# A change to a kernel

A Trainium2 kernel in raw Bass. Each change is traced through the code before it is run; then its result is given, and at the end why.

## The inputs

From the reference program:

~~~python
kernel_name = 'mk_early_fusion_d1_tok_img768_r4_eb64e7'
~~~

The reference program's inputs, by name, type and shape:

~~~text
x: float32 [32, 3, 64, 64]
txt: float32 [32, 128, 192]
L0_tok_ln_gamma: float32 [3840]
L0_tok_ln_beta: float32 [3840]
L0_tok_W: float32 [3840, 192]
L0_tok_b: float32 [192]
L0_attn_W_Q: float32 [12, 192, 64]
L0_attn_W_K: float32 [12, 192, 64]
L0_attn_W_V: float32 [12, 192, 64]
L0_attn_W_O: float32 [768, 192]
L0_ffn_Wr: float32 [192, 8]
L0_ffn_w1: float32 [8, 192, 768]
L0_ffn_b1: float32 [8, 768]
L0_ffn_w2: float32 [8, 768, 192]
L0_ffn_b2: float32 [8, 192]
~~~

## The kernel

This version passes the check below. Parts that the changes do not touch are left out, as marked.

~~~python
from contextlib import ExitStack
import concourse.bass as bass
from concourse import mybir
F32 = mybir.dt.float32
F16 = mybir.dt.float16
BF16 = mybir.dt.bfloat16
I32 = mybir.dt.int32
U32 = mybir.dt.uint32
ALU = mybir.AluOpType
ACT = mybir.ActivationFunctionType
X = mybir.AxisListType.X
P = 128
EPS = 1e-5
D = 192
NI, IT, TT = 32, 16, 128
SEQ = IT + TT
TOK = NI * SEQ
H, DH = 12, 64
HD = H * DH
NE, FF = 8, 768
CAP = int(TOK / NE * 1.5)
WC, EC, TC, ROW = D, D + 2, D + 3, D + 4
XP = 18
WS = 64.0
QS = 8.0
RS = 1024.0
NPAIR_A = 2
NPAIR = NPAIR_A + NI // 2
UNITS = 8
KB = [[(0, 0, 128)], [(128, 0, 64), (0, 64, 64)], [(64, 0, 128)]]
BLK = [P] * (CAP // P) + ([CAP % P] if CAP % P else [])
NB = len(BLK)
FB = CAP // P
HALF = CAP // 2
def head_of(pos):
    g, r = divmod(pos, 3)
    return 6 * (g // 2) + g % 2 + 2 * r
def build(nc, x, txt, gam, bet, wemb, bemb, wq, wk, wv, wo, wr, w1, b1, w2, b2, out):
    himg_d = nc.dram_tensor("himg_d", (NI * IT, D), F32, kind="Internal").ap()
    vimg_d = nc.dram_tensor("vimg_d", (NI * IT, 2, HD), F16, kind="Internal").ap()
    xg_d = nc.dram_tensor("xg_d", (NE * CAP, ROW), I32, kind="Internal").ap()
    with ExitStack() as ctx:
        def sb(name, shape, dt, c=ctx):
            return c.enter_context(nc.sbuf_tensor(name, shape, dt))
        def sem(name):
            return ctx.enter_context(nc.semaphore(name))
        def ps(name, shape, dt):
            return ctx.enter_context(nc.psum_tensor(name, shape, dt))
        ident = sb("ident", [P, P], F16)
# ... lines 50 to 52 left out
        tri = sb("tri", [P, P], F16)
        ones = sb("ones", [P, P], F16)
        rowmask = sb("rowmask", [P, 8, P], F16)
# ... lines 56 to 72 left out
        ops = ps("ops", [P, 512], F32)
        po = ps("po", [P, 512], F32)
        poh = po[:, :].bitcast(F16)
# ... lines 76 to 123 left out
        def load192(eng, dst, src, s):
            n = 0
            for b, parts in enumerate(KB):
                for r, p0, k in parts:
                    eng.dma_start(dst(b, p0, k), src(r, k)).then_inc(s, 16)
                    n += 1
            return n
        SPLITS = [(0, 0), (1, 1), (2, 0), (3, 1)]
        LDW = [16 * 6, 16 * 12, 16 * 6, 16 * (12 + 4)]
        def split_hi(a, n, what, place):
            a.wait_ge(ld_w[n], LDW[n])
            if what < 3:
                a.activation(wqkvh[:, what, 0:HD], stage[:, place, 0:HD], ACT.Copy, scale=QS)
                a.activation(wqkvh[:, what, HD:3 * HD], stage[:, place, HD:3 * HD], ACT.Copy, scale=WS).then_inc(sp_hi, 1)
            else:
                a.activation(wrh[:, :, :], wr32[:, :, :], ACT.Copy, scale=RS)
                a.activation(woh[:, :, :], stage[:, place, 0:6 * D].rearrange("p (c n) -> p c n", n=D),
                             ACT.Copy, scale=WS).then_inc(sp_hi, 1)
        def split_lo(v, n, what, place):
            v.wait_ge(ld_w[n], LDW[n])
            v.wait_ge(sp_hi, n + 1)
            if what < 2:
                v.scalar_tensor_tensor(wqkvl[:, what, 0:HD], stage[:, place, 0:HD], QS, wqkvh[:, what, 0:HD],
                                       ALU.mult, ALU.subtract)
                v.scalar_tensor_tensor(wqkvl[:, what, HD:3 * HD], stage[:, place, HD:3 * HD], WS,
                                       wqkvh[:, what, HD:3 * HD], ALU.mult, ALU.subtract).then_inc(sp_lo, 1)
            elif what == 3:
                v.scalar_tensor_tensor(wrl[:, :, :], wr32[:, 0:2, :], RS, wrh[:, 0:2, :], ALU.mult, ALU.subtract)
                v.scalar_tensor_tensor(wol[:, :, :], stage[:, place, 0:6 * D].rearrange("p (c n) -> p c n", n=D), WS,
                                       woh[:, :, :], ALU.mult, ALU.subtract).then_inc(sp_lo, 1)
        def evac_t(eng, w, odd):
            for q in range(odd, 8, 2):
                n = min(8, 60 - 8 * q)
                eng.wait_ge(e_tp, 8 * w + q + 1)
                if w and q == odd:
                    eng.wait_ge(e_ps, w)
                dst = tte[:, 8 * q:8 * q + n, :]
                src = ptp[odd][:, 0:n * P].rearrange("p (n q) -> p n q", n=n)
                if odd:
                    eng.tensor_copy(dst, src).then_inc(e_td, 1)
                else:
                    eng.activation(dst, src, ACT.Copy).then_inc(e_ta, 1)
        OFF = [(1, 1), (1, 0), (1, 2), (0, 1), (2, 1)]
        with nc.Block() as block:
# ... lines 168 to 211 left out
            def _(g):
                g.memset(ident[:, :], 0.0).then_inc(c_set, 1)
                g.memset(identb[:, :], 0.0).then_inc(c_set, 1)
                g.memset(maskt[:, :, :], 0.0).then_inc(c_set, 1)
                g.memset(maski[:, :, :], 0.0).then_inc(c_set, 1)
                g.memset(tri[:, :], 1.0).then_inc(c_set, 1)
                g.memset(ones[:, :], 1.0).then_inc(c_set, 1)
                g.memset(rowmask[:, :, :], 1.0).then_inc(c_set, 1)
                g.memset(seli[:, :], 1.0).then_inc(c_set, 1)
                g.memset(zrow[:, :, :], 0).then_inc(c_set, 1)
# ... lines 222 to 237 left out
                g.iota(iota8[:, :], pattern=[[1, NE]], base=0, channel_multiplier=0,
                       allow_small_or_imprecise_dtypes=True).then_inc(c_set, 1)
                g.iota(zid, pattern=[[P, NB], [1, 1]], base=TOK, channel_multiplier=1).then_inc(c_set, 1)
                g.wait_ge(c_set, 21)
# ... lines 242 to 262 left out
                for w in range(4):
                    g.wait_ge(e_nx, w + 1)
                    g.wait_ge(e_hi, w + 1)
                    if w >= 2:
                        g.wait_ge(e_tp, 8 * (w - 1))
                    g.tensor_tensor(nxl[:, w % 2], nx[:, :, :, :].rearrange("p s r c -> p s (r c)"), nxh[:, w % 2], ALU.subtract).then_inc(e_lo, 1)
                g.wait_ge(pref, 16 * (2 * NE + 2))
            @block.scalar
            def _(a):
                for n, (what, place) in enumerate(SPLITS[:2]):
                    split_hi(a, n, what, place)
                for h in range(2):
                    a.wait_ge(e_wg, 2 + h)
                    a.activation(weh[:, 15 * h:15 * h + 15, :], wg[:, 15 * h:15 * h + 15, :], ACT.Copy).then_inc(e_wh, 1)
                for w in range(4):
                    a.wait_ge(e_nx, w + 1)
                    if w >= 2:
                        a.wait_ge(e_tp, 8 * (w - 1))
                    a.activation(nxh[:, w % 2], nx[:, :, :, :].rearrange("p s r c -> p s (r c)"), ACT.Copy).then_inc(e_hi, 1)
                    if w >= 1:
                        evac_t(a, w - 1, 0)
# ... lines 284 to 287 left out
            def _(v):
# ... lines 289 to 308 left out
                for h in range(2):
                    v.wait_ge(e_wh, h + 1)
                    v.tensor_tensor(wel[:, 15 * h:15 * h + 15, :], wg[:, 15 * h:15 * h + 15, :],
                                    weh[:, 15 * h:15 * h + 15, :], ALU.subtract).then_inc(e_wl, 1)
                v.wait_ge(e_beta, 1)
                v.tensor_tensor(cb[:, :], po[:, 0:D], bb[:, :], ALU.add).then_inc(ec, 1)
                v.wait_ge(e_beta, 2)
                v.tensor_copy(b1t[:, :], pj[0][:, 0:NE * 6])
                v.wait_ge(e_rs, 1)
                def window(w):
                    if w:
                        v.wait_ge(e_lo, w)
                        v.wait_ge(e_hi, w)
                    rows = pad[:, :, :, 16 * w:16 * w + 16].rearrange("p c r w -> p (c r) w")
                    shifted = bass.AP(tensor=rows.tensor, offset=rows.offset, ap=[rows.ap[0], [1, 3], rows.ap[1], rows.ap[2]])
                    v.tensor_scalar(nx[:, :, :, :], shifted, emv[:, w, 0:1], ers[:, w:w + 1],
                                    ALU.subtract, ALU.mult).then_inc(e_nx, 1)
                window(0)
                window(1)
                for w in range(4):
# ... lines 329 to 334 left out
                    v.wait_ge(ec, 13)
                    v.scalar_tensor_tensor(him[:, w, :], ops[:, 0:D], 1.0 / WS, cb[:, :], ALU.mult, ALU.add).then_inc(e_him, 1)
            @block.tensor
            def _(pe):
# ... lines 339 to 377 left out
        att = ExitStack()
# ... lines 379 to 383 left out
        xn = sb("xn", [P, 2, D], F32, att)
        x16 = sb("x16", [P, 2, 2, 2 * D], F16, att)
# ... lines 386 to 400 left out
        at = sb("at", [P, 2, 2, 6, P], F16, att)
# ... lines 402 to 412 left out
        sm = sb("sm", [P, 8], F32, att)
        pk = sb("pk", [P, 2, 2], F32, att)
        ix = sb("ix", [P, 2, 2], F32, att)
        oh = sb("oh", [P, 2, 2, NE], F32, att)
        ma = sb("ma", [P, 4, NE], F16, att)
        mb = sb("mb", [P, 4, NE], F16, att)
        c4 = sb("c4", [P, 4 * NE], F32, att)
        pos = sb("pos", [P, 2, NE], F32, att)
        ohp = sb("ohp", [P, 2, 2, NE], F32, att)
        pk2 = sb("pk2", [P, 2, 2], F32, att)
        sl = sb("sl", [P, 2, 2], F32, att)
        ov = sb("ov", [P, 2, 2], F32, att)
        sli = sb("sli", [P, 2, 2], I32, att)
# ... lines 426 to 431 left out
        mimg = sb("mimg", [P, 4, NE], F16, att)
        ipre = sb("ipre", [P, NI * NE], F32, att)
        cimg = sb("cimg", [P, 4, NE], F32, att)
# ... lines 435 to 447 left out
        S = {n: sem(n) for n in names}
        def isb(p):
            return not isinstance(p, int) or p >= NPAIR_A
        def wait(eng, name, v):
            if isinstance(v, int) and v <= 0:
                return
            eng.wait_ge(S[name], v)
            if eng is nc.sync and not isinstance(v, int):
                fixed(eng)
        def fixed(eng):
            eng.nop(nofuse=True)
        class Chain:
            def __init__(self, name):
                self.name, self.n = name, 0
            def done(self, ins):
                ins.then_inc(S[self.name], 1)
                self.n = self.n + 1
                return ins
            def here(self, eng):
                eng.wait_ge(S[self.name], self.n)
        SLOTS = 11
        LAG_T, LAG_V = 2, 3
        def unit(u):
            return u // 4, u % 4
        def step_pe(pe, s, par, pre, pro, attn, post, place):
# ... lines 473 to 493 left out
            def transpose_x(p):
                wait(pe, "x16r", p + 1)
                wait(pe, "pjl", 10 * pp + 9)
                for j in range(2):
                    for b in range(3):
                        mm = pe.transpose(pjh[0][:, (3 * j + b) * P:(3 * j + b + 1) * P],
                                          x16[:, apar, j, b * P:(b + 1) * P], ident[:, :])
                mm.then_inc(S["xtp"], 1)
            for k in range(SLOTS):
# ... lines 503 to 533 left out
                        pe.transpose(bank[:, r * P:(r + 1) * P], ph[:, u % 2, r, :], ident[:, :])
                        mm = pe.transpose(bank[:, (3 + r) * P:(4 + r) * P], pl[:, u % 2, r, :], ident[:, :])
                    if isb(pa):
                        mm = pe.transpose(bank[:, 6 * P:7 * P], pi[:, u % 2, :, :, :].rearrange("p r t c -> p (r t c)"),
                                          ident[:, :])
                    mm.then_inc(S["ptd"], 1)
                if post:
                    post_pe(pe, k, pq, 1 - apar)
                if attn and LAG_V <= k:
                    u = k - LAG_V
                    j, g = unit(u)
                    wait(pe, "ptv" if u % 2 else "pta", 4 * pa + u // 2 + 1)
                    if u % 2 == 0:
                        wait(pe, "ond", 4 * pa + u // 2)
                    if u == 0 and isb(pa):
                        wait(pe, "vil", 16 * 12 * (pa - 1))
                    z = u % 2 * 192
                    if isb(pa):
                        for w in range(2):
                            mm = pe.matmul(ops[:, z:z + 192], pt[:, u % 2, 6, :],
                                           vi[:, apar, j, w, g, :, :].rearrange("p r d -> p (r d)"), start=w == 0, stop=False)
# ... lines 555 to 561 left out
                                       stop=st or r == 2)
                    mm.then_inc(S["pvd"], 1)
        TERMS = [(0, 0, 0), (0, 1, 1), (0, 2, 2), (1, 0, 0), (1, 1, 1)]
        def post_pe(pe, k, p, par):
            if k < 4:
                j, z = divmod(k, 2)
                wait(pe, *(("cpd", p) if k == 0 else ("ate", 4 * p + k)))
                wait(pe, "asl", 4 * p + 2 * j + 2)
                for c in range(6):
                    mm = pe.transpose(poh[:, c * P:(c + 1) * P], a16[:, par, j, z, c * P:(c + 1) * P], ident[:, :])
                mm.then_inc(S["atp"], 1)
            if k == 4:
                wait(pe, "ate", 4 * p + 4)
                for j in range(2):
                    n = 0
                    for c in range(6):
                        for z, w in ((0, woh), (0, wol), (1, woh)):
                            mm = pe.matmul(po[:, j * D:(j + 1) * D], at[:, j, z, c, :], w[:, c, :], start=n == 0, stop=n == 17)
                            n += 1
                mm.then_inc(S["wod"], 1)
            if k == 7:
                wait(pe, "h1d", p + 1)
                wait(pe, "l2l", p + 1)
                for j in range(2):
                    for b in range(3):
                        mm = pe.transpose(poh[:, (3 * j + b) * P:(3 * j + b + 1) * P], x2_of(p)[:, j, b * P:(b + 1) * P], ident[:, :])
                mm.then_inc(S["x2p"], 1)
            if k == 8:
                wait(pe, "x2e", p + 1)
                for j in range(2):
                    for n, (w, b, e) in enumerate(TERMS):
                        mm = pe.matmul(po[:, j * NE:(j + 1) * NE], x2t[:, e, j * P:(j + 1) * P], (wrh, wrl)[w][:, b, :],
                                       start=n == 0, stop=n == 4)
                mm.then_inc(S["rtd"], 1)
            if k == 10:
                wait(pe, "mhd", p + 1)
                if isb(p):
                    pe.matmul(po[:, 0:32], tri[:, :], ma[:, :, :].rearrange("p a e -> p (a e)"), start=True, stop=False)
                    mm = pe.matmul(po[:, 0:32], ones[:, :], mb[:, :, :].rearrange("p a e -> p (a e)"), start=False, stop=True)
                elif p == 0:
                    mm = pe.matmul(po[:, 0:NE], ident[:, :], mimg[:, 0, :], start=True, stop=True)
                else:
                    im = mimg[:, :, :].rearrange("p t e -> p (t e)")
                    pe.matmul(po[:, 0:32], tri[:, :], im, start=True, stop=True)
                    for q in range(8):
                        mm = pe.matmul(po[:, 32 * (q + 1):32 * (q + 2)], rowmask[:, q, :], im, start=True, stop=True)
                mm.then_inc(S["cud"], 1)
        def step_dve(v, ch, s, par, pre, pro, attn, post, place):
            pp, pa, pq, pr = s, s - 1, s - 2, s - 3
            apar = 1 - par
            def norm(b):
                j, hb = divmod(b, 2)
                wait(v, "pvd", 8 * pa + 2 * b + 2)
                wait(v, "exd", 8 * pa + 2 * b + 2)
                wait(v, "asl", 4 * pa + b - 1)
                wait(v, "ond", 4 * pa + b)
                v.reciprocal(ri[:, :], rs[:, j, 2 * hb:2 * hb + 2, :].rearrange("p g r -> p (g r)")).then_inc(S["rid"], 1)
                wait(v, "rid", 4 * pa + b + 1)
                v.tensor_tensor(a32[:, b % 2, :, :], ops[:, 0:384].rearrange("p (h d) -> p h d", h=6),
                                ri[:, :].unsqueeze(2).broadcast_to((P, 6, DH)), ALU.mult).then_inc(S["ond"], 1)
            for k in range(SLOTS + 1):
                if attn and k < UNITS:
# ... lines 624 to 626 left out
                    v.tensor_reduce(nm[:, k % 2, :], sps[k % 2][:, 0:3 * SEQ].rearrange("p (r c) -> p r c", r=3)[:, :, lo:SEQ],
                                    X, ALU.max, negate=True).then_inc(S["mxd"], 1)
                if attn and 1 <= k <= UNITS:
                    u = k - 1
                    wait(v, "exd", 8 * pa + u + 1)
                    wait(v, "ptd", 8 * pa + u - 1)
                    v.tensor_copy(ph[:, u % 2, :, :], p32[:, u % 2, :, IT:SEQ]).then_inc(S["phd"], 1)
                    if isb(pa):
                        v.tensor_copy(pi[:, u % 2, 0:3, 0, :], p32[:, u % 2, :, 0:IT]).then_inc(S["phi"], 1)
                if attn and k >= 5 and k % 2 == 1:
                    norm((k - 5) // 2)
                if place and k == 0:
                    place_dve(v, ch, pr)
                if pro and k < 10:
                    n = k
                    wait(v, "pjh", 10 * pp + n + 1)
                    bank = pj[k % 2]
                    if k < 6:
                        v.scalar_tensor_tensor(qk[:, par, 1, n, :, :, IT:SEQ], bank[:, :].rearrange("p (t j c) -> p t j c", t=2, j=2),
                                               1.0 / WS, qk[:, par, 0, n, :, :, IT:SEQ], ALU.mult, ALU.subtract).then_inc(S["pjl"], 1)
                    else:
                        j, hf = divmod(k - 6, 2)
                        v.scalar_tensor_tensor(v16[:, par, j, 1, hf * 384:(hf + 1) * 384], bank[:, 0:384], 1.0 / WS,
                                               v16[:, par, j, 0, hf * 384:(hf + 1) * 384], ALU.mult, ALU.subtract).then_inc(S["pjl"], 1)
                if attn and LAG_T <= k < LAG_T + UNITS and k % 2 == 1:
                    u = k - LAG_T
# ... lines 653 to 661 left out
                    ch.here(v)
                    fixed(v)
                    for j in range(2):
                        v.bn_aggr(mv[:, j, :], bst[:, j, :]).then_inc(S["stat"], 1)
                if pre and k == 4:
                    scaled(v, hin[:, (par + 1) % 2], mv, rstd, xn, s + 1, "rst", "x16r", "xna")
                if post and k < SLOTS:
                    post_dve(v, ch, k, pq)
        def evac_pt(f, pa, u):
            n = 7 if isb(pa) else 6
            return f(pt[:, u % 2, 0:n, :], ptp[u % 2][:, 0:n * P].rearrange("p (n c) -> p n c", n=n))
        def post_dve(v, ch, k, p):
            B = isb(p)
            if k == 4:
                wait(v, "wod", p + 1)
                wait(v, "hres_ld", 16 * (p + 1))
                wait(v, "outd", 32 * p)
                wait(v, "l2n", 2 * p)
                v.scalar_tensor_tensor(h1[:, :, :], po[:, 0:2 * D].rearrange("p (j n) -> p j n", j=2), 1.0 / WS, hres[:, p_par(p), :, :],
                                       ALU.mult, ALU.add).then_inc(S["h1d"], 1)
                wait(v, "h1d", p + 1)
                for j in range(2):
                    ch.done(v.bn_stats(bst2[:, j, :], h1[:, j, :]))
                ch.here(v)
                fixed(v)
                for j in range(2):
                    v.bn_aggr(mv2[:, j, :], bst2[:, j, :]).then_inc(S["st2"], 1)
            if k == 5:
                scaled(v, h1, mv2, rstd2, xn2, p, "l2r", "l2l", "l2n")
            if k == 8:
                wait(v, "rtd", p + 1)
                wait(v, "erd", p)
                ch.done(v.tensor_scalar(lg[:, :, :], po[:, 0:2 * NE].rearrange("p (j e) -> p j e", j=2), 1.0 / RS, None, ALU.mult))
                ch.here(v)
                fixed(v)
                for j in range(2):
# ... lines 698 to 700 left out
                for j in range(2):
                    ch.done(v.max_index(mi[:, j, :], mx[:, j, :], lg[:, j, :]))
                v.tensor_tensor(dl[:, :, :], mx[:, :, :], mx[:, :, 0:1].broadcast_to((P, 2, 8)), ALU.subtract).then_inc(S["dld"], 1)
                ch.here(v)
                t0 = 2 * p if not B else None
# ... lines 706 to 712 left out
                if B:
                    wait(v, "cud", p)
                    ch.done(v.tensor_tensor(ma[:, 0:2, :], oht[:, :, 0, :], oht[:, :, 1, :], ALU.add))
                    ch.here(v)
                    ch.done(v.tensor_copy(mb[:, 1:3, :], ma[:, 0:1, :].broadcast_to((P, 2, NE))))
                    v.tensor_tensor(mb[:, 3, :], ma[:, 0, :], ma[:, 1, :], ALU.add).then_inc(S["mhd"], 1)
                    ch.here(v)
                else:
                    v.tensor_tensor(mimg[:, t0:t0 + 2, :], oht[:, :, 0, :], oht[:, :, 1, :], ALU.add).then_inc(S["mhd"], 1)
            if k == 9:
                wait(v, "erd", p + 1)
                ch.done(v.tensor_reduce(sm[:, 0:2], exr[:, :, :], X, ALU.add))
                ch.here(v)
                ch.done(v.reciprocal(sm[:, 2:4], sm[:, 0:2]))
                ch.here(v)
                ch.done(v.tensor_tensor(pk[:, :, :], exr[:, :, 0:2], sm[:, 2:4].unsqueeze(2).broadcast_to((P, 2, 2)), ALU.mult))
# ... lines 729 to 736 left out
                ch.done(v.tensor_tensor(r_[:, :, WC:WC + 2].bitcast(F32), pk[:, :, :], sm[:, 6:8].unsqueeze(2).broadcast_to((P, 2, 2)), ALU.mult))
                ch.done(v.tensor_copy(r_[:, :, EC].bitcast(F32), (ix[:, :, 0] if B else iximg[:, 2 * p:2 * p + 2, 0])))
                if B:
                    ch.done(v.tensor_copy(r_[:, :, TC], tid[:, :]))
                    ch.here(v)
                    ch.done(v.tensor_scalar(tid[:, :], tid[:, :], float(2 * SEQ), None, ALU.add))
            if k == 10:
                wait(v, "cud", p + 1)
                if B:
                    wait(v, "sld", p)
                    v.tensor_copy(c4[:, :], po[:, 0:32]).then_inc(S["cpd"], 1)
                elif p == 0:
                    v.tensor_copy(cimg[:, 0, :], po[:, 0:NE]).then_inc(S["cpd"], 1)
                else:
                    wait(v, "cpd", 1)
                    ch.done(v.tensor_copy(ipre[:, :].rearrange("p (t j e) -> p t j e", t=4, j=8),
                                          po[:, 32:288].rearrange("p (j t e) -> p t j e", j=8, t=4)))
                    ch.here(v)
                    v.tensor_copy(cimg[:, :, :], po[:, 0:32].rearrange("p (t e) -> p t e", t=4)).then_inc(S["cpd"], 1)
        def place_dve(v, ch, p):
            wait(v, "cpd", p + 1)
            if isb(p):
                b0 = 2 * (p - 2)
                cur = tb[:, bass.ds(b0 * NE, NE)].unsqueeze(1).broadcast_to((P, 2, NE))
                cc = c4[:, :].rearrange("p (a e) -> p a e", a=4)
                ch.done(v.tensor_tensor(pos[:, :, :], cc[:, 0:2, :], cur, ALU.add))
                ch.done(v.tensor_tensor(tb[:, bass.ds((b0 + 1) * NE, 2 * NE)].rearrange("p (a e) -> p a e", a=2), cc[:, 2:4, :], cur, ALU.add))
                ch.here(v)
                ch.done(v.tensor_tensor(pos[:, :, :], pos[:, :, :],
                                        ipre[:, bass.ds(b0 * NE, 2 * NE)].rearrange("p (a e) -> p a e", a=2), ALU.add))
                ch.here(v)
                slots(v, ch, ohp[:, :, :, :], oh[:, :, :, :], pos[:, :, :], pk2[:, :, :], sl[:, :, :], ov[:, :, :],
                      ix[:, :, :], sli[:, :, :], 2, "sld", p)
            elif p == 1:
                ip = ipre[:, :].rearrange("p (t j e) -> p t j e", t=4, j=8)
                for t in range(1, 4):
                    tot = ipre[:, (8 * t - 1) * NE:8 * t * NE]
                    ch.here(v)
                    ch.done(v.tensor_tensor(cimg[:, t, :], cimg[:, t, :], tot, ALU.add))
                    i = v.tensor_tensor(ip[:, t], ip[:, t], tot.unsqueeze(1).broadcast_to((P, 8, NE)), ALU.add)
                    if t < 3:
                        ch.done(i)
                    else:
                        i.then_inc(S["sld"], 2)
        def slots(v, ch, ohp_, oh_, pos_, pk_, sl_, ov_, ix_, sli_, n, name, p, also=lambda: None):
            ch.done(v.tensor_tensor(ohp_, oh_, pos_.unsqueeze(2).broadcast_to((P, n, 2, NE)), ALU.mult))
            ch.here(v)
            ch.done(v.tensor_reduce(pk_, ohp_, X, ALU.add))
            ch.here(v)
            ch.done(v.scalar_tensor_tensor(sl_, ix_, float(CAP), pk_, ALU.mult, ALU.add))
            ch.done(v.tensor_scalar(ov_, pk_, float(CAP), 65536.0, ALU.is_ge, ALU.mult))
            also()
            ch.here(v)
            if p is not None:
                wait(v, "dsp", 64 * (p - 2))
            v.tensor_tensor(sli_, sl_, ov_, ALU.add).then_inc(S[name], 1)
        def p_par(p):
            return PAR[0]
        PAR = [0]
        def step_act(a, s, par, pre, pro, attn, post, place):
            pp, pa, pq = s, s - 1, s - 2
            for k in range(SLOTS + 1):
# ... lines 799 to 809 left out
                if pre and k == 10:
                    wait(a, "xtp", s + 2)
                    a.activation(xt[:, 1 - par, :, :].rearrange("p b (j c) -> p j b c", j=2),
                                 pjh[0][:, 0:6 * P].rearrange("p (j b c) -> p j b c", j=2, b=3), ACT.Copy).then_inc(S["xte"], 1)
                if pro and k < 10:
                    n = k
# ... lines 816 to 824 left out
                    if k < 6:
                        a.activation(qk[:, par, 0, n, :, :, IT:SEQ], bank[:, :].rearrange("p (t j c) -> p t j c", t=2, j=2),
                                     ACT.Copy, scale=1.0 / WS).then_inc(S["pjh"], 1)
                    else:
                        j, hf = divmod(k - 6, 2)
                        a.activation(v16[:, par, j, 0, hf * 384:(hf + 1) * 384], bank[:, 0:384], ACT.Copy,
                                     scale=1.0 / WS).then_inc(S["pjh"], 1)
                if attn and LAG_T <= k < LAG_T + UNITS and k % 2 == 0:
                    u = k - LAG_T
                    wait(a, "ptd", 8 * pa + u + 1)
                    wait(a, "pvd", 8 * pa + u - 1)
                    evac_pt(lambda o, i: a.activation(o, i, ACT.Copy), pa, u).then_inc(S["pta"], 1)
                if attn and k >= 5 and k % 2 == 1:
                    b = (k - 5) // 2
                    j, hb = divmod(b, 2)
                    wait(a, "ond", 4 * pa + b + 1)
                    if b == 0:
                        wait(a, "atp", 4 * (pa - 1))
                    a.activation(a16[:, 1 - par, j, 0, hb * 384:(hb + 1) * 384].rearrange("p (h d) -> p h d", h=6),
                                 a32[:, b % 2, :, :], ACT.Copy).then_inc(S["ash"], 1)
                if pre and k == 5:
                    wait(a, "xna", 2 * (s + 1) + 2)
                    wait(a, "xtp", s)
                    a.activation(x16[:, 1 - par, :, 0:D], xn[:, :, :], ACT.Copy).then_inc(S["xnh"], 1)
                if post:
                    p = pq
                    if k == 5:
                        wait(a, "l2n", 2 * p + 2)
                        if isb(p):
                            wait(a, "dsp", 64 * (p - 3))
                        a.activation(x2_of(p)[:, :, 0:D], xn2[:, :, :], ACT.Copy).then_inc(S["l2h"], 1)
                    if k < 4:
                        j, z = divmod(k, 2)
                        wait(a, "atp", 4 * p + k + 1)
                        a.activation(at[:, j, z, :, :], poh[:, 0:6 * P].rearrange("p (c q) -> p c q", c=6), ACT.Copy).then_inc(S["ate"], 1)
                    if k == 7:
                        wait(a, "x2p", p + 1)
                        a.activation(x2t[:, :, :].rearrange("p b (j c) -> p j b c", j=2),
                                     poh[:, 0:6 * P].rearrange("p (j b c) -> p j b c", j=2, b=3), ACT.Copy).then_inc(S["x2e"], 1)
                    if k == 8:
                        wait(a, "dld", p + 1)
                        a.activation(exr[:, :, :], dl[:, :, :], ACT.Exp).then_inc(S["erd"], 1)
        def inv_std(g, c, rstd_, mv_, var, name, p):
            wait(g, var, 2 * p + 2)
            fixed(g)
            c.done(g.tensor_scalar(rstd_, mv_[:, :, 1], EPS, None, ALU.add))
            c.here(g)
            g.tensor_tensor(rstd_, rstd_, halfc[:, 0:2], ALU.pow).then_inc(S[name], 1)
        def scaled(v, h_, mv_, rstd_, xn_, p, inv, split, name):
            wait(v, inv, p + 1)
            wait(v, split, p)
            fixed(v)
            for j in range(2):
                v.tensor_scalar(xn_[:, j, :], h_[:, j, :], mv_[:, j, 0:1], rstd_[:, j:j + 1], ALU.subtract, ALU.mult).then_inc(S[name], 1)
        def x2_of(p):
            return (rows[:, PAR[0], :, 0:D] if isb(p) else rimg[:, 2 * p:2 * p + 2, 0:D]).bitcast(F16)
        def step_pool(g, c, s, par, pre, pro, attn, post, place):
            pp, pa, pq, pr = s, s - 1, s - 2, s - 3
            apar = 1 - par
            def split_a(b):
                j, hb = divmod(b, 2)
                wait(g, "ash", 4 * pa + b + 1)
                dst = [a16[:, apar, j, z, hb * 384:(hb + 1) * 384].rearrange("p (h d) -> p h d", h=6) for z in range(2)]
                g.tensor_tensor(dst[1], a32[:, b % 2, :, :], dst[0], ALU.subtract).then_inc(S["asl"], 1)
            for k in range(SLOTS + 1):
                if pro and isb(pp) and k == 0:
# ... lines 891 to 896 left out
                if attn and 1 <= k <= UNITS:
                    u = k - 1
                    wait(g, "phd", 8 * pa + u + 1)
                    if isb(pa):
                        wait(g, "phi", 8 * (pa - 2) + u + 1)
                        g.tensor_tensor(pi[:, u % 2, 0:3, 1, :], p32[:, u % 2, :, 0:IT], pi[:, u % 2, 0:3, 0, :], ALU.subtract).then_inc(S["pli"], 1)
                        wait(g, "pli", 8 * (pa - 2) + u + 1)
                    g.tensor_tensor(pl[:, u % 2, :, :], p32[:, u % 2, :, IT:SEQ], ph[:, u % 2, :, :], ALU.subtract).then_inc(S["pll"], 1)
                if place and isb(pr) and 1 <= k <= 4:
                    j, kk = divmod(k - 1, 2)
                    if k == 1:
                        wait(g, "sld", pr + 1)
                    fixed(g)
                    g.indirect_dma_start(xg_d, bass.IndirectOffsetOnAxis(ap=sli[:, j, kk:kk + 1], axis=0),
                                         rows[:, apar, j, :], None, bounds_check=NE * CAP - 1, oob_is_err=False).then_inc(S["dsp"], 16)
                if attn and k >= 5 and k % 2 == 1:
                    split_a((k - 5) // 2)
                if pre and k == 3:
                    inv_std(g, c, rstd[:, :], mv, "stat", "rst", s + 1)
                if pre and k == 6:
                    x_ = x16[:, (par + 1) % 2]
                    wait(g, "xnh", s + 2)
                    g.tensor_tensor(x_[:, :, D:2 * D], xn[:, :, :], x_[:, :, 0:D], ALU.subtract).then_inc(S["x16r"], 1)
                if post and k == 5:
                    inv_std(g, c, rstd2[:, :], mv2, "st2", "l2r", pq)
                if post and k == 6:
                    wait(g, "l2h", pq + 1)
                    x_ = x2_of(pq)
                    g.tensor_tensor(x_[:, :, D:2 * D], xn2[:, :, :], x_[:, :, 0:D], ALU.subtract).then_inc(S["l2l"], 1)
                if pro and not isb(pp) and k == 8:
                    wait(g, "pjl", 10 * pp + 6)
                    g.tensor_copy(kimg[:, :, :, 256 * pp:256 * (pp + 1)].rearrange("p z m (j c) -> p z m j c", j=2),
                                  qk[:, par, :, :, 1, :, IT:SEQ]).then_inc(S["kcp"], 1)
        def h_of(p):
            if isb(p):
                return txt[bass.ds(2 * (p - 2), 2)].rearrange("t p n -> p t n")
            return himg_d[256 * p:256 * (p + 1)].rearrange("(t p) n -> p t n", t=2)
        out_i = out[0:TOK, :].rearrange("(b s) n -> b s n", s=SEQ)
        def step_sp(sp, s, par, pre, pro, attn, post, place):
            pp, pa, pq = s, s - 1, s - 2
            if pre:
# ... lines 938 to 972 left out
        def stages(s):
            return dict(pre=0 <= s + 1 < NPAIR, pro=0 <= s < NPAIR, attn=0 <= s - 1 < NPAIR, post=0 <= s - 2 < NPAIR,
                        place=0 <= s - 3 < NPAIR)
        def run(eng, f, chain=None):
# ... lines 977 to 1006 left out
        def finish_pool(g, c):
            g.wait_ge(S["init"], 2)
            for t in range(4):
                for kk in range(2):
                    g.indirect_dma_start(xg_d, bass.IndirectOffsetOnAxis(ap=slia[:, t, kk:kk + 1], axis=0), rimg[:, t, :], None,
                                         bounds_check=NE * CAP - 1, oob_is_err=False).then_inc(S["dsp"], 16)
            g.wait_ge(S["dsp"], 64 * (NPAIR - NPAIR_A + 2))
        with nc.Block() as block:
            @block.sync
            def _(sp):
                sp.wait_ge(S["init"], 1)
                run(sp, lambda s, par, st: step_sp(sp, s, par, **st))
                sp.wait_ge(S["outd"], 32 * NPAIR)
            @block.gpsimd
            def _(g):
# ... lines 1022 to 1034 left out
            def _(a):
                run(a, lambda s, par, st: step_act(a, s, par, **st))
            @block.vector
            def _(v):
                ch = Chain("chain")
                v.wait_ge(S["init"], 1)
                run(v, lambda s, par, st: step_dve(v, ch, s, par, **st), ch)
                finish_dve(v, ch)
            @block.tensor
            def _(pe):
                run(pe, lambda s, par, st: step_pe(pe, s, par, **st))
# ... lines 1046 to 1064 left out
        NX = (NB + 1) // 2
        NQ = 12
        F2AT = {0: 0, 2: 1, 4: 2, 6: 3, 8: 4, 9: 5, 11: 6}
        PREP0 = 7
        def m_sp(sp, t, par, prep, one, two):
            if prep:
# ... lines 1071 to 1076 left out
                for b, parts in enumerate(KB):
                    for r, p0, k in parts:
                        sp.dma_start(stage[p0:p0 + k, place, b * FF:(b + 1) * FF], w1[e, r:r + k, :].rearrange("o r n -> (o r) n")).then_inc(S["w1d"], 16)
                wait(sp, "xld", 32 * n)
                wait(sp, "gtp", NX * (n - 1))
                wait(sp, "sel", 2 * (n - 1))
                sp.dma_start(xg[:, place, 0:FB, :], xg_d[bass.ds(n * CAP, FB * P), :].rearrange("(b p) n -> p b n", p=P)).then_inc(S["xld"], 16)
                sp.dma_start(xg[0:CAP - FB * P, place, FB, :], xg_d[bass.ds(n * CAP + FB * P, CAP - FB * P), :]).then_inc(S["xld"], 16)
                wait(sp, "w2d", 16 * n)
                wait(sp, "w2ld", n - 1)
# ... lines 1087 to 1089 left out
                wait(sp, "y1d", NB * (n - 1))
                sp.dma_start(b2s[:, place, :], b2[e].broadcast_to((P, D))).then_inc(S["b2d"], 16)
        def m_pe(pe, t, par, prep, one, two):
            def rows_t(q):
                if q == 0:
                    wait(pe, "xld", 32 * (t + 2))
                wait(pe, "gte", NX * (t + 1) + q - 1)
                for b in range(2 * q, min(2 * q + 2, NB)):
                    for c in range(3):
                        o = xtb[q % 2][:, ((b % 2) * 3 + c) * P:((b % 2) * 3 + c) * P + BLK[b]]
                        mm = pe.transpose(o, xg[0:BLK[b], 1 - par, b, c * DH:(c + 1) * DH].bitcast(F16), ident[0:BLK[b], 0:BLK[b]])
                mm.then_inc(S["gtp"], 1)
# ... lines 1102 to 1129 left out
        def m_act(a, t, par, prep, one, two):
            def w1_hi():
                wait(a, "w1d", 16 * 4 * (t + 2))
                wait(a, "f1d", NQ * t)
                a.activation(w1h[:, 1 - par, :, :], stage[:, 1 - par, 0:3 * FF].rearrange("p (b n) -> p b n", b=3), ACT.Copy,
                             scale=WS).then_inc(S["w1hd"], 1)
            for q in range(NQ):
                if one:
# ... lines 1138 to 1145 left out
                    wait(a, "gld", NQ * t + q + 1)
                    a.activation(h16[:, par, 0, m, hf * HALF:(hf + 1) * HALF], g32[:, q % 2, :], ACT.Copy).then_inc(S["hhd"], 1)
                if one and q == 1:
                    wait(a, "w2d", 16 * (t + 1))
# ... lines 1150 to 1154 left out
                if two and q in F2AT:
# ... lines 1156 to 1158 left out
                    if u == 0:
                        wait(a, "sel", 2 * (tt + 1))
                        wait(a, "add", 16 * NB * tt)
                    a.activation(y2[0:n, u, :], y1[0:n, u % 2, :], ACT.Copy, scale=wsel[0:n, 1 - par, 2, u:u + 1]).then_inc(S["y2d"], 1)
            if prep and not one:
                w1_hi()
        def m_dve(v, ch, t, par, prep, one, two):
            def w1_lo():
                wait(v, "w1hd", t + 2)
                v.scalar_tensor_tensor(w1l[:, 1 - par, :, :], stage[:, 1 - par, 0:2 * FF].rearrange("p (b n) -> p b n", b=2), WS,
                                       w1h[:, 1 - par, 0:2, :], ALU.mult, ALU.subtract).then_inc(S["w1ld"], 1)
            def rows_e(q):
                wait(v, "gtp", NX * (t + 1) + q + 1)
                for b in range(2 * q, min(2 * q + 2, NB)):
                    i = v.tensor_copy(xgt[:, 1 - par, :, b * P:b * P + BLK[b]],
                                      xtb[q % 2][:, (b % 2) * 3 * P:((b % 2) * 3 + 3) * P].rearrange("p (c n) -> p c n", c=3)[:, :, 0:BLK[b]])
                i.then_inc(S["gte"], 1)
            def choose():
                wait(v, "xld", 32 * (t + 1))
                wait(v, "add", 16 * NB * (t - 1))
                x_ = xg[:, par]
                wt = [x_[:, :, WC + z].bitcast(F32) for z in range(2)]
                fixed(v)
                for z, op in ((0, ALU.is_equal), (1, ALU.not_equal)):
                    ch.done(v.scalar_tensor_tensor(wsel[:, par, z, :], x_[:, :, EC].bitcast(F32), iota8[:, bass.ds(t, 1)],
                                                   wt[z], op, ALU.mult))
                v.tensor_copy(tok[:, par, :, 0], x_[:, :, TC]).then_inc(S["sel"], 1)
                ch.here(v)
                v.tensor_tensor(wsel[:, par, 2, :], wsel[:, par, 0, :], wsel[:, par, 1, :], ALU.add).then_inc(S["sel"], 1)
# ... lines 1188 to 1216 left out
        def m_pool(g, t, par, prep, one, two):
            if two:
                tt = t - 1
                for u, n in enumerate(BLK):
                    wait(g, "y2d", NB * tt + u + 1)
                    if u == 0:
                        wait(g, "sel", 2 * (tt + 1))
                        wait(g, "add", 16 * NB * tt)
                    fixed(g)
                    g.indirect_dma_start(out, bass.IndirectOffsetOnAxis(ap=tok[0:n, 1 - par, u, :], axis=0),
                                         y2[0:n, u, :], None, compute_op=ALU.add).then_inc(S["add"], 16)
        def steps(eng, f, chain=None):
# ... lines 1229 to 1243 left out
            def _(sp):
                steps(sp, lambda *a: m_sp(sp, *a))
                sp.wait_ge(S["add"], 16 * NB * NE)
            @block.gpsimd
            def _(g):
                steps(g, lambda *a: m_pool(g, *a))
            @block.scalar
            def _(a):
                steps(a, lambda *b: m_act(a, *b))
            @block.vector
            def _(v):
                v.memset(xg[:, :, FB, :], 0).then_inc(S["xgz"], 1)
                ch = Chain("mchain")
                steps(v, lambda *a: m_dve(v, ch, *a), ch)
            @block.tensor
            def _(pe):
                steps(pe, lambda *a: m_pe(pe, *a))
INS = ["x", "txt", "L0_tok_ln_gamma", "L0_tok_ln_beta", "L0_tok_W", "L0_tok_b", "L0_attn_W_Q", "L0_attn_W_K", "L0_attn_W_V",
       "L0_attn_W_O", "L0_ffn_Wr", "L0_ffn_w1", "L0_ffn_b1", "L0_ffn_w2", "L0_ffn_b2"]
def kernel(**inputs):
# ... lines 1264 to 1268 left out
    for name in INS:
        a = np.ascontiguousarray(inputs[name])
        arrays[f"in_{name}"] = a
        args.append(nc.dram_tensor(f"in_{name}", a.shape, mybir.dt.from_np(a.dtype), kind="ExternalInput").ap())
    out = nc.dram_tensor("out", (TOK + CAP, D), F32, kind="ExternalOutput").ap()
# ... lines 1274 to 1277 left out
~~~

## The check

Each version is built for the chip and then run in the instruction-level simulator with its race detector on. The run must end, and the outputs must be finite and agree with the reference within bounds. A version can fail by a data race, a semaphore race, a deadlock, NaN or inf, wrong values, a read of memory that it has not written, or a refusal by the build. The simulator fills memory that was never written with NaN and refuses most reads of bytes that still belong to an earlier tile. The race detector takes semaphore waits and drains, with what follows from them, as order. Queue order serves between TensorE's matmuls and transposes, except in the row-tile case below; on another engine it does not order a compute instruction's write after an earlier compute instruction's read, whatever the distance. It also counts as data races, when nothing orders them, two engines on one PSUM bank and 32-partition quadrant, reads included; two matmuls from different row tiles of one tiling mode into one bank and quadrant; and two Pool instructions in which different Q7 cores both read or both write the same 16 partitions, the cores being counted from each operand's start partition. A wait on an engine's compute instruction covers its earlier compute instructions. Most reads of SBUF or PSUM bytes last written under another tensor's name are refused, padding included.

## Change 1, to the kernel above

~~~diff
--- before.py
+++ after.py
@@ -416,7 +416,6 @@
         oh = sb("oh", [P, 2, 2, NE], F32, att)
         ma = sb("ma", [P, 4, NE], F16, att)
         mb = sb("mb", [P, 4, NE], F16, att)
-        c4 = sb("c4", [P, 4 * NE], F32, att)
         pos = sb("pos", [P, 2, NE], F32, att)
         ohp = sb("ohp", [P, 2, 2, NE], F32, att)
         pk2 = sb("pk2", [P, 2, 2], F32, att)
@@ -537,6 +536,8 @@
                         mm = pe.transpose(bank[:, 6 * P:7 * P], pi[:, u % 2, :, :, :].rearrange("p r t c -> p (r t c)"),
                                           ident[:, :])
                     mm.then_inc(S["ptd"], 1)
+                if place and k == (1 if isb(s - 3) else 0):
+                    count_pe(pe, s - 3)
                 if post:
                     post_pe(pe, k, pq, 1 - apar)
                 if attn and LAG_V <= k:
@@ -565,7 +566,12 @@
         def post_pe(pe, k, p, par):
             if k < 4:
                 j, z = divmod(k, 2)
-                wait(pe, *(("cpd", p) if k == 0 else ("ate", 4 * p + k)))
+                if k == 0:
+                    wait(pe, "dld", p)
+                    if isinstance(p, int) and 0 < p < 3:
+                        wait(pe, "cpd", p)
+                else:
+                    wait(pe, "ate", 4 * p + k)
                 wait(pe, "asl", 4 * p + 2 * j + 2)
                 for c in range(6):
                     mm = pe.transpose(poh[:, c * P:(c + 1) * P], a16[:, par, j, z, c * P:(c + 1) * P], ident[:, :])
@@ -579,33 +585,35 @@
                             mm = pe.matmul(po[:, j * D:(j + 1) * D], at[:, j, z, c, :], w[:, c, :], start=n == 0, stop=n == 17)
                             n += 1
                 mm.then_inc(S["wod"], 1)
-            if k == 7:
+            if k == 8:
                 wait(pe, "h1d", p + 1)
                 wait(pe, "l2l", p + 1)
                 for j in range(2):
                     for b in range(3):
                         mm = pe.transpose(poh[:, (3 * j + b) * P:(3 * j + b + 1) * P], x2_of(p)[:, j, b * P:(b + 1) * P], ident[:, :])
                 mm.then_inc(S["x2p"], 1)
-            if k == 8:
+            if k == 9:
                 wait(pe, "x2e", p + 1)
                 for j in range(2):
                     for n, (w, b, e) in enumerate(TERMS):
                         mm = pe.matmul(po[:, j * NE:(j + 1) * NE], x2t[:, e, j * P:(j + 1) * P], (wrh, wrl)[w][:, b, :],
                                        start=n == 0, stop=n == 4)
                 mm.then_inc(S["rtd"], 1)
-            if k == 10:
-                wait(pe, "mhd", p + 1)
-                if isb(p):
-                    pe.matmul(po[:, 0:32], tri[:, :], ma[:, :, :].rearrange("p a e -> p (a e)"), start=True, stop=False)
-                    mm = pe.matmul(po[:, 0:32], ones[:, :], mb[:, :, :].rearrange("p a e -> p (a e)"), start=False, stop=True)
-                elif p == 0:
-                    mm = pe.matmul(po[:, 0:NE], ident[:, :], mimg[:, 0, :], start=True, stop=True)
-                else:
-                    im = mimg[:, :, :].rearrange("p t e -> p (t e)")
-                    pe.matmul(po[:, 0:32], tri[:, :], im, start=True, stop=True)
-                    for q in range(8):
-                        mm = pe.matmul(po[:, 32 * (q + 1):32 * (q + 2)], rowmask[:, q, :], im, start=True, stop=True)
-                mm.then_inc(S["cud"], 1)
+        def count_pe(pe, p):
+            wait(pe, "mhd", p + 1)
+            if isb(p):
+                wait(pe, "sld", p)
+                cc = ops[:, 384:416]
+                pe.matmul(cc, tri[:, :], ma[:, :, :].rearrange("p a e -> p (a e)"), start=True, stop=False)
+                mm = pe.matmul(cc, ones[:, :], mb[:, :, :].rearrange("p a e -> p (a e)"), start=False, stop=True)
+            elif p == 0:
+                mm = pe.matmul(po[:, 0:NE], ident[:, :], mimg[:, 0, :], start=True, stop=True)
+            else:
+                im = mimg[:, :, :].rearrange("p t e -> p (t e)")
+                pe.matmul(po[:, 0:32], tri[:, :], im, start=True, stop=True)
+                for q in range(8):
+                    mm = pe.matmul(po[:, 32 * (q + 1):32 * (q + 2)], rowmask[:, q, :], im, start=True, stop=True)
+            mm.then_inc(S["cud"], 1)
         def step_dve(v, ch, s, par, pre, pro, attn, post, place):
             pp, pa, pq, pr = s, s - 1, s - 2, s - 3
             apar = 1 - par
@@ -635,8 +643,6 @@
                         v.tensor_copy(pi[:, u % 2, 0:3, 0, :], p32[:, u % 2, :, 0:IT]).then_inc(S["phi"], 1)
                 if attn and k >= 5 and k % 2 == 1:
                     norm((k - 5) // 2)
-                if place and k == 0:
-                    place_dve(v, ch, pr)
                 if pro and k < 10:
                     n = k
                     wait(v, "pjh", 10 * pp + n + 1)
@@ -665,6 +671,8 @@
                         v.bn_aggr(mv[:, j, :], bst[:, j, :]).then_inc(S["stat"], 1)
                 if pre and k == 4:
                     scaled(v, hin[:, (par + 1) % 2], mv, rstd, xn, s + 1, "rst", "x16r", "xna")
+                if place and k == (2 if isb(pr) else 0):
+                    place_dve(v, ch, pr)
                 if post and k < SLOTS:
                     post_dve(v, ch, k, pq)
         def evac_pt(f, pa, u):
@@ -672,7 +680,11 @@
             return f(pt[:, u % 2, 0:n, :], ptp[u % 2][:, 0:n * P].rearrange("p (n c) -> p n c", n=n))
         def post_dve(v, ch, k, p):
             B = isb(p)
-            if k == 4:
+            if k < 4:
+                j, z = divmod(k, 2)
+                wait(v, "atp", 4 * p + k + 1)
+                v.tensor_copy(at[:, j, z, :, :], poh[:, 0:6 * P].rearrange("p (c q) -> p c q", c=6)).then_inc(S["ate"], 1)
+            if k == 5:
                 wait(v, "wod", p + 1)
                 wait(v, "hres_ld", 16 * (p + 1))
                 wait(v, "outd", 32 * p)
@@ -686,9 +698,9 @@
                 fixed(v)
                 for j in range(2):
                     v.bn_aggr(mv2[:, j, :], bst2[:, j, :]).then_inc(S["st2"], 1)
-            if k == 5:
+            if k == 6:
                 scaled(v, h1, mv2, rstd2, xn2, p, "l2r", "l2l", "l2n")
-            if k == 8:
+            if k == 9:
                 wait(v, "rtd", p + 1)
                 wait(v, "erd", p)
                 ch.done(v.tensor_scalar(lg[:, :, :], po[:, 0:2 * NE].rearrange("p (j e) -> p j e", j=2), 1.0 / RS, None, ALU.mult))
@@ -719,7 +731,7 @@
                     ch.here(v)
                 else:
                     v.tensor_tensor(mimg[:, t0:t0 + 2, :], oht[:, :, 0, :], oht[:, :, 1, :], ALU.add).then_inc(S["mhd"], 1)
-            if k == 9:
+            if k == 10:
                 wait(v, "erd", p + 1)
                 ch.done(v.tensor_reduce(sm[:, 0:2], exr[:, :, :], X, ALU.add))
                 ch.here(v)
@@ -740,25 +752,12 @@
                     ch.done(v.tensor_copy(r_[:, :, TC], tid[:, :]))
                     ch.here(v)
                     ch.done(v.tensor_scalar(tid[:, :], tid[:, :], float(2 * SEQ), None, ALU.add))
-            if k == 10:
-                wait(v, "cud", p + 1)
-                if B:
-                    wait(v, "sld", p)
-                    v.tensor_copy(c4[:, :], po[:, 0:32]).then_inc(S["cpd"], 1)
-                elif p == 0:
-                    v.tensor_copy(cimg[:, 0, :], po[:, 0:NE]).then_inc(S["cpd"], 1)
-                else:
-                    wait(v, "cpd", 1)
-                    ch.done(v.tensor_copy(ipre[:, :].rearrange("p (t j e) -> p t j e", t=4, j=8),
-                                          po[:, 32:288].rearrange("p (j t e) -> p t j e", j=8, t=4)))
-                    ch.here(v)
-                    v.tensor_copy(cimg[:, :, :], po[:, 0:32].rearrange("p (t e) -> p t e", t=4)).then_inc(S["cpd"], 1)
         def place_dve(v, ch, p):
-            wait(v, "cpd", p + 1)
+            wait(v, "cud", p + 1)
             if isb(p):
                 b0 = 2 * (p - 2)
                 cur = tb[:, bass.ds(b0 * NE, NE)].unsqueeze(1).broadcast_to((P, 2, NE))
-                cc = c4[:, :].rearrange("p (a e) -> p a e", a=4)
+                cc = ops[:, 384:416].rearrange("p (a e) -> p a e", a=4)
                 ch.done(v.tensor_tensor(pos[:, :, :], cc[:, 0:2, :], cur, ALU.add))
                 ch.done(v.tensor_tensor(tb[:, bass.ds((b0 + 1) * NE, 2 * NE)].rearrange("p (a e) -> p a e", a=2), cc[:, 2:4, :], cur, ALU.add))
                 ch.here(v)
@@ -767,7 +766,15 @@
                 ch.here(v)
                 slots(v, ch, ohp[:, :, :, :], oh[:, :, :, :], pos[:, :, :], pk2[:, :, :], sl[:, :, :], ov[:, :, :],
                       ix[:, :, :], sli[:, :, :], 2, "sld", p)
-            elif p == 1:
+            elif p == 0:
+                v.tensor_copy(cimg[:, 0, :], po[:, 0:NE]).then_inc(S["cpd"], 1)
+            else:
+                wait(v, "cpd", 1)
+                ch.done(v.tensor_copy(ipre[:, :].rearrange("p (t j e) -> p t j e", t=4, j=8),
+                                      po[:, 32:288].rearrange("p (j t e) -> p t j e", j=8, t=4)))
+                ch.here(v)
+                ch.done(v.tensor_copy(cimg[:, :, :], po[:, 0:32].rearrange("p (t e) -> p t e", t=4)))
+                v.sem_inc(S["cpd"], 1)
                 ip = ipre[:, :].rearrange("p (t j e) -> p t j e", t=4, j=8)
                 for t in range(1, 4):
                     tot = ipre[:, (8 * t - 1) * NE:8 * t * NE]
@@ -848,20 +855,16 @@
                     a.activation(x16[:, 1 - par, :, 0:D], xn[:, :, :], ACT.Copy).then_inc(S["xnh"], 1)
                 if post:
                     p = pq
-                    if k == 5:
+                    if k == 6:
                         wait(a, "l2n", 2 * p + 2)
                         if isb(p):
                             wait(a, "dsp", 64 * (p - 3))
                         a.activation(x2_of(p)[:, :, 0:D], xn2[:, :, :], ACT.Copy).then_inc(S["l2h"], 1)
-                    if k < 4:
-                        j, z = divmod(k, 2)
-                        wait(a, "atp", 4 * p + k + 1)
-                        a.activation(at[:, j, z, :, :], poh[:, 0:6 * P].rearrange("p (c q) -> p c q", c=6), ACT.Copy).then_inc(S["ate"], 1)
-                    if k == 7:
+                    if k == 8:
                         wait(a, "x2p", p + 1)
                         a.activation(x2t[:, :, :].rearrange("p b (j c) -> p j b c", j=2),
                                      poh[:, 0:6 * P].rearrange("p (j b c) -> p j b c", j=2, b=3), ACT.Copy).then_inc(S["x2e"], 1)
-                    if k == 8:
+                    if k == 9:
                         wait(a, "dld", p + 1)
                         a.activation(exr[:, :, :], dl[:, :, :], ACT.Exp).then_inc(S["erd"], 1)
         def inv_std(g, c, rstd_, mv_, var, name, p):
@@ -902,9 +905,9 @@
                         g.tensor_tensor(pi[:, u % 2, 0:3, 1, :], p32[:, u % 2, :, 0:IT], pi[:, u % 2, 0:3, 0, :], ALU.subtract).then_inc(S["pli"], 1)
                         wait(g, "pli", 8 * (pa - 2) + u + 1)
                     g.tensor_tensor(pl[:, u % 2, :, :], p32[:, u % 2, :, IT:SEQ], ph[:, u % 2, :, :], ALU.subtract).then_inc(S["pll"], 1)
-                if place and isb(pr) and 1 <= k <= 4:
-                    j, kk = divmod(k - 1, 2)
-                    if k == 1:
+                if place and isb(pr) and 3 <= k <= 6:
+                    j, kk = divmod(k - 3, 2)
+                    if k == 3:
                         wait(g, "sld", pr + 1)
                     fixed(g)
                     g.indirect_dma_start(xg_d, bass.IndirectOffsetOnAxis(ap=sli[:, j, kk:kk + 1], axis=0),
@@ -913,16 +916,16 @@
                     split_a((k - 5) // 2)
                 if pre and k == 3:
                     inv_std(g, c, rstd[:, :], mv, "stat", "rst", s + 1)
-                if pre and k == 6:
-                    x_ = x16[:, (par + 1) % 2]
-                    wait(g, "xnh", s + 2)
-                    g.tensor_tensor(x_[:, :, D:2 * D], xn[:, :, :], x_[:, :, 0:D], ALU.subtract).then_inc(S["x16r"], 1)
                 if post and k == 5:
                     inv_std(g, c, rstd2[:, :], mv2, "st2", "l2r", pq)
                 if post and k == 6:
                     wait(g, "l2h", pq + 1)
                     x_ = x2_of(pq)
                     g.tensor_tensor(x_[:, :, D:2 * D], xn2[:, :, :], x_[:, :, 0:D], ALU.subtract).then_inc(S["l2l"], 1)
+                if pre and k == 7:
+                    x_ = x16[:, (par + 1) % 2]
+                    wait(g, "xnh", s + 2)
+                    g.tensor_tensor(x_[:, :, D:2 * D], xn[:, :, :], x_[:, :, 0:D], ALU.subtract).then_inc(S["x16r"], 1)
                 if pro and not isb(pp) and k == 8:
                     wait(g, "pjl", 10 * pp + 6)
                     g.tensor_copy(kimg[:, :, :, 256 * pp:256 * (pp + 1)].rearrange("p z m (j c) -> p z m j c", j=2),
~~~

### Trace

1. Hunks in order.
- `c4` is removed.
- `step_pe`: `count_pe(pe, s - 3)` is called at k=1 (text pair) or k=0 (image pair), before `post_pe`.
- `post_pe` k=0: the wait `cpd >= p` becomes `dld >= p`, plus `cpd >= p` for p = 1, 2.
- `post_pe`: `x2p` transposes move 7→8, router matmuls 8→9; the count leaves k=10 for `count_pe`. Text pairs write `ops[:, 384:416]` after `wait sld p`; image pairs still write `po`.
- `step_dve`: `place_dve` moves from k=0 to k=2 (text) or to a later spot in k=0 (image).
- `post_dve`: gains the `poh` → `at` copy (`ate`); k 4→5, 5→6, 8→9, 9→10; the old k=10 copies go.
- `place_dve`: waits `cud`, reads `ops[:, 384:416]`; the image copies move here; for p=1 `cpd` rises by `v.sem_inc`.
- `step_act`: loses the `at` copy; 5→6, 7→8, 8→9.
- `step_pool`: scatter at k=3..6; the `x16r` split moves 6→7.

2. Legality. `ops` is [128, 512] fp32, 2048 bytes per partition, one bank. Columns 384:416 fit. `tensor_tensor(pos, cc, cur)` has one PSUM input and one SBUF input. The Trainium skill, "PSUM — Partial Sum Buffer", allows VectorE one tensor input from PSUM, and any dtype on a read, so the fp16 read of `poh` is legal too. Columns 384:416 are written under the name `ops` by `count_pe`, and `wait(v, "cud", p + 1)` puts the read after them.

3. Pair numbering. In step s, pa = s-1, pq = s-2, pr = s-3; NPAIR = 18. `count_pe` runs p=0 at s=3, p=1 at s=4, p=2 (first text pair) at s=5, p=17 at s=20. `run` is left out.

4. Is `po` safe for p=0 at s=3, k=0? The count writes `po[:, 0:8]` after `mhd >= 1`. That increment is a VectorE instruction issued after the `lg` read of `po` in the same block, so it covers that read. `post_pe(k=0, p=1)` then waits `dld >= 1` and `cpd >= 1`. VectorE gives `cpd` = 1 through `then_inc` on the copy into `cimg[:, 0, :]`. The `poh` transposes therefore follow the copy's completion.

5. The same question for p=1 at s=4, k=0. TensorE writes `po[:, 0:288]` and raises `cud` to 2. VectorE runs:
- `ch.done(tensor_copy(ipre, po[:, 32:288]))`, then `ch.here(v)`;
- `ch.done(tensor_copy(cimg, po[:, 0:32]))`;
- `v.sem_inc(S["cpd"], 1)`, with no `ch.here` between it and the copy.
TensorE in `post_pe(k=0, p=2)` waits `dld >= 2` (earlier, step 3), `cpd >= 2` and `asl >= 10`. It then writes `poh[:, 0:768]`, bytes 0..1535, which include bytes 0..127 that the `cimg` copy reads. The PSUM page says an increment on a sequencer-only instruction is no completion signal, since the sequencer waits only for dispatch; it lists semaphore operations in that class. So `cpd` = 2 shows that the `ipre` copy finished (by `ch.here`), but not the `cimg` copy. `asl >= 10` comes from `split_a(1)` of pa=2 in step 3, before the copy was issued. No printed wait orders the transposes after that read. This is an unordered read and write on the `po` bank, at s=4.

6. Does the text count in `ops` race with the previous pair's last `norm`? Take s=5, p=2. `norm(3)` of pa=3 runs at step 4, k=11, and reads `ops[:, 0:384]` on all four quadrants, raising `ond` to 16. TensorE's printed waits in step 5 before the count:
- `mhd >= 3`: VectorE step 4, k=9, issued before `norm(3)`;
- `sld >= 2`: the `then_inc(S["sld"], 2)` of step 4, k=0;
- `post_pe(k=0, p=3)`: `dld >= 3`, also VectorE step 4, k=9, issued before `norm(3)`, and `asl >= 14`, from `split_a(1)`, which implies only `ond >= 14`.
`ond >= 16` is waited at k=3 (`4 * pa + u // 2` with pa=4, u=0), after the count. `post_pe` k=1 comes after the count and waits `asl >= 14` again; `asl >= 16` arrives at k=2. The projection and score waits at k=0, 1 lie in lines 503 to 533 and 473 to 493, which are left out. On the printed lines nothing puts the k=1 write after the k=11 read, and the check counts two engines on one bank and quadrant as a race. This stays open.

7. Does VectorE's read of `ops[:, 384:416]` at k=2 race with the PV matmuls at k=3? PV u=0 writes `ops[:, 0:192]` after `pta >= 17`, `ond >= 16` and `vil`, all earlier than or unrelated to `place_dve`. TensorE at k=2 waits `ate >= 4p + 2`, the VectorE copy of k=1, issued before `place_dve`. In k=3, `post_pe` is called before the PV block and waits `ate >= 4p + 3`. That increment is the `post_dve` k=2 copy, issued just after `place_dve`, and a wait on a compute instruction covers the engine's earlier compute instructions. For s=5, pq=3: `ate >= 15`. For s=12, pq=10: `ate >= 43`. At s=19 and 20 `attn` is false, so no PV matmul is issued. The `ate` wait closes it.

8. Accumulation bits. The count's `start=True` clears the bits of the whole `ops` bank. The last PV group (u=7, k=10 of the step before) has ended in queue order, and the next opens at k=3 with its own start for text pairs. No group is open at k=1. Data in columns 0:384 is kept.

9. Reuse of columns 384:416. For p=3 at s=6, `wait sld >= 3` is the increment in `slots` for p=2, which follows both reads of `cc`. For p=17 the value is 17, given by p=16. The counts agree: 2 after p=1, p+1 after text pair p.

10. Removed waits. `cpd >= p` guarded `po` against the old k=10 copy; the last VectorE read of `po` for a text pair is now `lg`, covered by `dld >= p`. `wait(v, "cud", p)` before rewriting `ma` at k=9 is met by the count at k=1 of that step. `oh` is read by `slots` at k=2 and rewritten at k=9 in lines left out.

11. Deadlock? VectorE k=2 waits `cud` from TensorE k=1, whose waits come from the previous step. `slots` waits `dsp >= 64 * (p - 2)`, scatters of the previous step. At k=5 Pool waits `st2` from VectorE k=5, after `norm(0)`; `split_a(0)` needs `ash`, which needs only that `norm`. ScalarE k=6 waits `l2n`, which needs `l2r` from Pool k=5. TensorE k=8 waits `l2l` from Pool k=6. `x16r` at k=7 feeds `transpose_x`, whose slot is left out; ScalarE evacuates it at k=10. No cycle appears in the printed lines.

12. Weighing. The first fault met is step 5, at s=4: the `cimg` copy out of `po[:, 0:32]` is unordered against the `poh` transposes, because `cpd` rises on a bare `sem_inc`. It exists on every schedule, unless the detector treats that increment as covering the copy. Step 6 is second, at s=5, and could be closed by an unprinted wait. Both are data races on a PSUM bank, so the version is expected to fail with a data race.

Verdict before the run: it fails with a data race (chance of passing: 14 in 100).

### Result

The version failed with a data race.

~~~text
PsumBankConflict: PSUM bank conflict (core 0): PE WRITE(po) and the earlier DVE READ(po) both use PSUM bank 7, partitions 0-31, and nothing orders them: the earlier instruction is DVE instruction #324 and engine PE is only synchronized with DVE instructions through #323.
Prior Instruction I-4139 : DVE TensorCopy wait:S[chain]>=43 out=[dt.float32@cimg_set:[[32, 128], [1, 32]]] in=[dt.float32@po_set:[[512, 128], [1, 32]]]  update:S[chain]++1
Current Instruction I-7293 :  PE Matmult wait:S[asl]>=10 out=[dt.float16@po_set:[[1024, 128], [1, 128]]] in=[dt.float16@ident_set:[[128, 128], [1, 128]], dt.float16@a16_set:[[6144, 128], [1, 128]]] start_tensor_calc=True stop_tensor_calc=True is_transpose=True tile_size=(128, 128) tile_position=(0, 0) 
~~~

## Trying a fix

Step 5: PE, waiting `asl`>=10, is synchronized only through DVE #323; #324 is the `cimg` copy from `po`, bank 7. `cpd` must rise after `chain` covers it. Step 6's uncovered `norm(3)` read is the same slip at the text count; waiting for `ond` there mends it.

~~~diff
--- before.py
+++ after.py
@@ -538,4 +538,6 @@
                     mm.then_inc(S["ptd"], 1)
                 if place and k == (1 if isb(s - 3) else 0):
+                    if post and isb(s - 3):
+                        wait(pe, "ond", 4 * pq + 4)
                     count_pe(pe, s - 3)
                 if post:
@@ -775,4 +777,5 @@
                 ch.here(v)
                 ch.done(v.tensor_copy(cimg[:, :, :], po[:, 0:32].rearrange("p (t e) -> p t e", t=4)))
+                ch.here(v)
                 v.sem_inc(S["cpd"], 1)
                 ip = ipre[:, :].rearrange("p (t j e) -> p t j e", t=4, j=8)
~~~

`ch.here(v)` makes `cpd` = 2 cover both image copies. The `ond` wait covers `norm(3)` of pair `pq` before `ops` is overwritten; that norm depends only on TensorE work of the previous step, so no cycle arises. At s=19 it asks for 72, the final count, and at s=20 `post` is false, so no impossible count is waited for. A race resting on left-out lines remains the main risk, but passing is likelier. Chance of passing: 77 in 100.

The patched version passed the check.

The run confirms both hunks together, in the simulator only, not on a chip; neither was tested alone. `ch.here(v)` cures the reported fault. The `ond` wait rests on step 6, whose left-out waits may already suffice, so calling that read "uncovered" goes beyond the printed lines. Nor is it "the same slip": step 6 asks whether TensorE has any wait that covers `norm(3)`, whose read carries its own `ond` increment, and no bare `sem_inc` is involved. "depends only on TensorE work of the previous step" is false: `norm` also waits `exd` from ScalarE and `asl` from Pool. Those counts belong to the units of that same earlier step, so the printed lines still show no cycle.

## Why change 1 failed

The Trainium skill, "PSUM — Partial Sum Buffer", gives the rule: semaphore operations run on the sequencer, which waits only for the dispatch of earlier engine instructions. Before the change, the `cimg` copy carried `.then_inc(S["cpd"], 1)` itself, so `cpd` rose on its completion. A chip is exposed too: by the same page, a TensorE write and a VectorE read on one bank and quadrant at once raise `PSUM_COLLISION`, and the read can return wrong data (not run).

The trace in hindsight. The forecast was right, and step 5 decided it. Step 10 holds one false detail: "met by the count at k=1 of that step"; for p=2 the value `cud` = 2 comes from the image count at k=0 of s=4. Step 11 holds another: `ash` for b=0 does not need only that `norm`, since ScalarE also waits `atp >= 4 * (pa - 1)`; the previous step's transposes meet that wait, so no cycle follows from it. The doubt in step 12 is settled: the detector does not take the bare `sem_inc` as covering the copy. Step 6 rested on left-out waits and stays unsettled: the check stopped at the earlier conflict, and the patched version adds the `ond` wait without a run that shows it was needed. Steps 3, 10 and 11 leaned on left-out lines of `run`, `post_dve` and `step_pe`.

To carry over. When a moved PSUM copy already spends its increment on one semaphore and a second is raised by a separate `sem_inc`, check that a wait on the copy's completion or a drain stands before that `sem_inc`, or that the engine which waits on it has another wait that covers the copy. Otherwise that engine may overwrite the bank during the read.
